# GroupNorm convolution block followed by an expert-choice mixture-of-experts feed-forward layer

A Trainium2 kernel in raw Bass, and a series of changes to it. Each change is traced through the code, then its result is given.

The kernel streams eight batches through SBUF. For each batch it centres and normalises x, applies two pointwise convolutions with a residual add, stores the tokens, and forms gate logits from which every expert picks its eight best tokens. Statistics are summed by TensorE matmuls, finished on VectorE and ScalarE, and spread back over the pixels through the PSUM banks `bc` and `cv`. In the tail the picked rows are gathered, normalised and pooled per expert, sent through the expert layers in two passes (`PASSES`, batches 0 to 5 and 6 to 7), added up where pixels coincide, and scattered to the outputs. Each engine runs its own instruction stream, and counting semaphores such as `bc_used`, `pooled_ready`, `z_done` and `row_ready` order the shared SBUF regions and PSUM banks.

## The inputs

The reference program's inputs, by name, type and shape:

~~~text
x: float32 [8, 64, 128, 128]
L0_conv_gn_w: float32 [64]
L0_conv_gn_b: float32 [64]
L0_conv_w1: float32 [64, 64]
L0_conv_b1: float32 [64]
L0_conv_w2: float32 [64, 64]
L0_conv_b2: float32 [64]
L0_ffn_gate_w: float32 [32, 64]
L0_ffn_gate_b: float32 [32]
L0_ffn_weight1: float32 [32, 65, 256]
L0_ffn_weight2: float32 [32, 257, 64]
~~~

## The kernel

This version passes the check below. Parts that the changes do not touch are left out, as marked.

~~~python
from contextlib import ExitStack
import concourse.bass as bass
from concourse import mybir
F32 = mybir.dt.float32
F32R = mybir.dt.float32r
U32 = mybir.dt.uint32
ALU = mybir.AluOpType
ACT = mybir.ActivationFunctionType
AX = mybir.AxisListType
P = 128
C = 64
HALVES = 2
NB = 8
PIX = 128 * 128
HW = PIX // HALVES
CH = 512
SUB = 256
UN = 2 * CH
NU = HW // UN
NG = NU // 2
NE = 32
K = 8
HID = 256
EPS_C = 1e-6
EPS = 1e-5
GN_GROUP = 8
GATHERS = K * NE // P
PASSES = ((0, 6), (6, 8))
ADDS = ((0, 3), (3, 6), (6, 7), (7, 8))
SCATTERS = tuple((b, g) for b0 in (0, 3) for g in range(2) for b in range(b0, b0 + 3)) + ((6, 0), (7, 0), (6, 1), (7, 1))
PIECES = 4
PIECE = HW // 2 // PIECES
RING = 6
CAND = PIECES * K
MRG = 2 * CAND + PIECES
SQC = 3
C_JOBS = {(0, 0): 0, (0, 1): 1, (0, 2): 2, (1, 0): 3, (2, 0): 4, (2, 1): 5, (2, 2): 6, (3, 0): 7}
S_JOBS = {(4, 0): 0, (4, 1): 1, (4, 2): 2, (5, 0): 3, (5, 1): 4, (5, 2): 5, (6, 0): 6, (6, 1): 7}
L_JOBS = {(1, 1): 0, (1, 2): 1, (3, 1): 2, (3, 2): 3}
E_JOBS = {(7, 1): 0, (7, 2): 1}
M_JOB = (7, 0)
L_UNITS = (0, 1, 4, 5)
VALUES_AT = {1: 0, 2: 1, 3: 2, 4: 3}
PLACES_AT = {2: 0, 3: 1, 4: 2, 5: 3}
EXPLOG_AT = {3: 0, 4: 1, 5: 2, 6: 3}
LATE_ADDS = (6, 7)
DIAGS_AT, PAIR_AT, NORM_AT = (1, 2, 3), (2, 4, 5), (5, 6, 7)
def jobs_of(it):
    p1, tl = it + 1 < NB, 1 <= it <= NB
    jobs = {}
    if p1:
        jobs.update({at: ("C", k) for at, k in C_JOBS.items()})
        jobs.update({at: ("S", k) for at, k in S_JOBS.items()})
    if tl:
        jobs[M_JOB] = ("M", it - 1)
        if it < NB:
            jobs.update({at: ("L", k) for at, k in L_JOBS.items()})
    if it == NB - 1:
        jobs.update({at: ("E", k) for at, k in E_JOBS.items()})
    if it == NB:
        jobs.update({(0, k): ("E", k) for k in (2, 3)})
    return jobs
def job_count(it, kind, k):
    before = sum(len(jobs_of(i)) for i in range(-1, it))
    order = [jobs_of(it)[at] for at in sorted(jobs_of(it))]
    return before + order.index((kind, k)) + 1
def scaled(t, k):
    if t < NB - 1:
        return job_count(t + 1, "L", k)
    return job_count(NB - 1 + k // 2, "E", k)
def mean_count(n, k):
    return k // 2 + 1 if n == 0 else NG + 2 * (n - 1) + k // 4 + 1
def mk_metaformer_kernel(nc, x, gn_w, gn_b, w1T, b1, w2T, b2, gateT, gate_b, e_w1, e_w2, e_b2, *outs):
    ctx = ExitStack()
    with ctx:
        def sb(name, shape, dt=F32):
            return ctx.enter_context(nc.sbuf_tensor(name, shape, dt))
        def banks(name, n=1):
            return ctx.enter_context(nc.psum_tensor(name, [P, n * CH], F32))
        def sem(name):
            return ctx.enter_context(nc.semaphore(name))
# ... lines 82 to 141 left out
        def batches(ap):
            return ap.rearrange("p (b g c) -> p b g c", b=NB, g=GATHERS)
# ... lines 144 to 148 left out
        eb2 = gbd[0:NE, :]
        eq = xs[0][:, HW // 2:HW].rearrange("p (b f i) -> p b f i", b=NB, f=GATHERS)
        late = lg[:, 2 * PIECE:4 * PIECE]
        pool_f = late[0:C + 1, 0:NE * NB + 3 * NB]
        zsq = [eq[:, 6:8].rearrange("p b f i -> p (b f i)"), late[:, CH:2 * CH]]
        diags = [eq[:, 7 - p % 2].rearrange("p f i -> p (f i)") for p in range(3)] + [late[:, 2 * CH:3 * CH]]
        hg = us[1][:, 0:4 * CH]
        ht = us[1][:, 4 * CH:5 * CH]
        eot = us[1][:, 5 * CH:7 * CH]
        zc = us[1][:, 7 * CH:9 * CH].rearrange("p (b g c) -> p b g c", b=NB, g=GATHERS)
        id2 = gcen
        eb2t = w1n[0][:, 0:NE]
        bc, cv = banks("bc", 2), banks("cv", 2)
        tl, st1, st2 = banks("tl", 2), banks("st1"), banks("st2")
        lgp, pt = tl[:, 0:CH], tl[:, CH:2 * CH]
        first_banks = [bc, cv]
        bc_of = [bc[:, 0:CH], bc[:, CH:2 * CH]]
        pc, pd = cv[:, 0:CH], cv[:, CH:2 * CH]
        gn_p = bc[:, 0:2]
        gnb_p = bc[:, 2:3]
        mrg_p = bc[:, CH:CH + 4 * MRG]
        h_banks, add_banks = (st1[:], pt, pd, pc), (lgp, st2[:])
        w_in, x_in = sem("w_in"), [sem(f"x_in{m}") for m in range(NG)]
        const_p, const_v, const_d, const_t = sem("const_p"), sem("const_v"), sem("const_d"), sem("const_t")
        sumx_done, mean_ready, mean_steps = sem("sumx_done"), sem("mean_ready"), sem("mean_steps")
        bc_filled, bc_used = sem("bc_filled"), sem("bc_used")
        sqc_done, sumsq_done = sem("sqc_done"), sem("sumsq_done")
        lnv_done, y0_ready, rstd_steps, rstd_ready = (sem(n) for n in ("lnv_done", "y0_ready", "rstd_steps", "rstd_ready"))
# ... lines 177 to 184 left out
        ln2_steps, rstd2_ready = sem("ln2_steps"), sem("rstd2_ready")
        top_steps, top_ready, expl_done, cnd4_ready = (sem(n) for n in ("top_steps", "top_ready", "expl_done", "cnd4_ready"))
        mrg_steps, bias_ready, tval_done, idx_ready = (sem(n) for n in ("mrg_steps", "bias_ready", "tval_done", "idx_ready"))
        idx_out = sem("idx_out")
        rows_in = [sem("rows_in0"), sem("rows_in1")]
        scattered = [sem(f"scattered{i}") for i in range(len(outs))]
        zero_ready, ht_ready = sem("zero_ready"), sem("ht_ready")
        t2_done = sem("t2_done")
        ln_steps, rvar_ready, rln_done, ry_ready = (sem(n) for n in ("ln_steps", "rvar_ready", "rln_done", "ry_ready"))
        z_ready, pool_done, pooled_ready = (sem(n) for n in ("z_ready", "pool_done", "pooled_ready"))
        ew_in, l1_done, gelu_done, l2_done = (sem(n) for n in ("ew_in", "l1_done", "gelu_done", "l2_done"))
        eo_ready, ob_done, diag_ready = (sem(n) for n in ("eo_ready", "ob_done", "diag_ready"))
        pxr_done, eq_ready, z_done, add_done, row_ready = (
            sem(n) for n in ("pxr_done", "eq_ready", "z_done", "add_done", "row_ready"))
# ... lines 199 to 202 left out
        RSTD_STEPS, GN_STEPS, LN2_STEPS, TOP_STEPS, MRG_STEPS = 4, 7, 5, 11, 11
        def unit(buf, u, ring=NU):
            j = u % ring
            return buf[:, UN * j:UN * (j + 1)]
        def half_chunk(buf, u, h, sl):
            return buf[C * h:C * h + C, UN * u + CH * sl:UN * u + CH * sl + CH]
        bc_l = bc[:].rearrange("p (sl i r) -> p i sl r", sl=2, i=2)
        def place(b, i):
            return PIECE * ((PIECES * b + i) % RING)
        def piece(b, i):
            return lg[:, place(b, i):place(b, i) + PIECE]
        def used(eng, it, kind, k):
            eng.wait_ge(bc_used, job_count(it, kind, k))
        def wait(eng, s, value):
            if value > 0:
                eng.wait_ge(s, value)
        class Steps:
            def __init__(self, eng, s, base):
                self.eng, self.sem, self.base, self.n = eng, s, base, 0
# ... lines 222 to 230 left out
        def _(sp):
            def load(b, m, slot):
                for h in range(HALVES):
                    sp.dma_start(xs[slot][C * h:C * h + C, 2 * UN * m:2 * UN * (m + 1)], x_h[b, h, :, m, :]).then_inc(x_in[m], 16)
            for m in range(NG):
                load(0, m, 0)
            for vec, src in enumerate((gn_w, gn_b, b1, b2)):
                for h in range(HALVES):
                    sp.dma_start(vecs[C * h:C * h + C, vec:vec + 1], src.rearrange("(c a) -> c a", a=1)).then_inc(w_in, 16)
            for g in range(4):
                sp.dma_start(gate_bias[NE * g:NE * g + NE, :], gate_b.rearrange("(e a) -> e a", a=1)).then_inc(w_in, 16)
# ... lines 242 to 278 left out
        def _(pe):
            def sum_group(dst, src, m, ring, first):
                for sub in range(2):
                    for w in range(2):
                        for sl in range(2):
                            c, q, col = 2 * w + sl, 2 * m + sub, UN * ((2 * m + w) % ring) + CH * sl + SUB * sub
                            mm = pe.matmul(dst[32 * c:32 * c + 32], stat_w[:, q, :], src[:, col:col + SUB],
                                           start=first and m == 0 and sub == 0, stop=True, skip_group_check=True)
                return mm
            def conv1(b, par, u):
                if u == 0:
                    pe.wait_ge(w1n_ready, 2 * b + 1)
                wait(pe, x1_done, NU * b + u)
                for h, sl in ((0, 0), (1, 1), (0, 1), (1, 0)):
                    r = slice(C * h, C * h + C)
                    mm = pe.matmul(cv[C * sl:C * sl + C, CH * h:CH * h + CH], w1n[par][r, r], half_chunk(us[par], u, h, sl),
                                   start=True, stop=True)
                mm.then_inc(c_done, 1)
            def conv2(b, u):
                pe.wait_ge(h_done, NU * b + u + 1)
                for sl, h in ((0, 0), (1, 1), (0, 1), (1, 0)):
                    r = slice(C * sl, C * sl + C)
                    mm = pe.matmul(cv[C * h:C * h + C, CH * sl:CH * sl + CH], w2bd[r, r], hid[r, CH * h:CH * h + CH],
                                   start=True, stop=True)
                mm.then_inc(d_done, 1)
            def tokens(b, par, u):
                pe.wait_ge(x1_done, NU * b + u + 1)
                wait(pe, tok_done, NU * b + u)
                wait(pe, lcopy_done, NU * b + u)
                for k in range(8):
                    mm = pe.transpose(tl[:, P * k:P * k + P], unit(xs[par], u)[:, k:UN:8], ident[:])
                mm.then_inc(t_done, 1)
            def logits(b, par, u):
                pe.wait_ge(tok_done, NU * b + u + 1)
                for sl in range(2):
                    for sub in range(2):
                        for h in range(2):
                            c, col = 2 * sub + h, UN * u + CH * sl + SUB * sub
                            mm = pe.matmul(lgp[NE * c:NE * c + NE, SUB * sl:SUB * sl + SUB], gcen[:, NE * h:NE * h + NE],
                                           xs[par][:, col:col + SUB], start=True, stop=True)
                mm.then_inc(e_done, 1)
            def x1_sums(b, par, m):
                if m == 0:
                    wait(pe, var2_ready, b)
                if m == 2 and b == NB - 1:
                    pe.wait_ge(var2_ready, NB)
                pe.wait_ge(x1_done, NU * b + 2 * m + 2)
                sum_group(st2[:, 0:SUB], xs[par], m, NU, True)
            def x1_square_sums(b, m):
                pe.wait_ge(sqx_done, NU * b + 2 * m + 2)
                sum_group(st2[:, SUB:2 * SUB], sqx, m, 2, False).then_inc(grp_done, 1)
            def x_sums(n, m):
                if m == 0:
                    wait(pe, rstd_ready, n)
                pe.wait_ge(x_in[m], 32 * (n + 1))
                mm = sum_group(st1[:, 0:SUB], xs[n % 2], m, NU, True)
                if m % 2 == 1:
                    mm.then_inc(sumx_done, 1)
            def first_x_sums(m):
                pe.wait_ge(x_in[m], 32)
                wait(pe, mean_ready, m)
                sum_group(st2[:, 0:SUB], xs[0], m, NU, True).then_inc(sumx_done, 1)
            def xc_square_sums(n, m):
                pe.wait_ge(sqc_done, NU * n + 2 * m + 2)
                sum_group(st1[:, SUB:2 * SUB], sqc, m, SQC, n == 0).then_inc(sumsq_done, 1)
            def spread_at(it, at):
                if at in jobs_of(it):
                    spread_stat(it, *jobs_of(it)[at])
            def spread_stat(it, kind, k):
                n, t, out = it + 1, it - 1, bc
                if kind == "L" and k == 0:
                    pe.wait_ge(rstd2_ready, t + 1)
                if kind == "L" and k == 2 and it == NB - 1:
                    pe.wait_ge(eq_ready, 1)
                if kind == "E":
                    pe.wait_ge(rstd2_ready, NB + k // 2)
                if kind == "C":
                    pe.wait_ge(mean_ready, mean_count(n, k))
                    if n == 0:
                        pe.wait_ge(const_v, 2)
                if kind == "S" and k == 0:
                    pe.wait_ge(rstd_ready, n + 1)
                if it >= 0 and (kind, k) == jobs_of(it)[min(jobs_of(it))]:
                    pe.wait_ge(w1n_ready, 2 * min(it + 1, NB))
                if it < 0:
                    out = first_banks[k % 2]
                    wait(pe, bc_used, job_count(it, kind, k) - 2)
                else:
                    wait(pe, bc_used, job_count(it, kind, k) - 1)
                if kind == "M":
                    pe.wait_ge(cnd4_ready, k + 1)
                    if it == NB - 1:
                        pe.wait_ge(eq_ready, 3)
                    pe.matmul(mrg_p, fold[:].rearrange("p g e -> p (g e)"), cnd4[:].rearrange("p r c -> p (r c)"),
                              start=True, stop=True).then_inc(bc_filled, 1)
                    return
                for i in range(2):
                    for sl in range(2):
                        if kind in ("L", "E"):
                            u = L_UNITS[k] + 2 * i
                            c, w = 2 * (u % 2) + sl, 4 * C * (u // 2)
                            weights, stat = spread[32 * c:32 * c + 32, w:w + 4 * C:2], rstd2_s
                        else:
                            c, w = 2 * (k % 2) + sl, 2 * C * (2 * (k // 2) + i)
                            weights, stat = spread[32 * c:32 * c + 32, w:w + 2 * C], mean_s if kind == "C" else rstd_s
                        mm = pe.matmul(out[:, CH * sl + SUB * i:CH * sl + SUB * i + SUB], weights,
                                       stat[32 * c:32 * c + 32, :], start=True, stop=True)
                mm.then_inc(bc_filled, 1)
            def norm_sums(n):
                pe.wait_ge(gnred_ready, 2 * (n + 1))
                if n == 0:
                    pe.wait_ge(const_p, 2)
                    pe.wait_ge(w_in, 16 * 18)
                pe.matmul(gn_p, gsel[:], gs[:], start=True, stop=True).then_inc(gnps_done, 1)
            def norm_bias(n):
                pe.wait_ge(gnbias_ready, n + 1)
                pe.matmul(gnb_p, w1bd[:], gt[:, 7:8], start=True, stop=True).then_inc(gnps_done, 1)
            def step(it, s):
                par, n = it % 2, it + 1
# ... lines 398 to 457 left out
            def pool_rows(b0, b1):
                for b in range(b0, b1):
                    for g in range(GATHERS):
                        mm = pe.matmul(pc[0:C, NE * b:NE * b + NE], zs[:, b, g, :], esel[:],
                                       start=(g == 0), stop=(g == GATHERS - 1))
                mm.then_inc(pool_done, 1)
            def spread_pixels(p):
                pe.wait_ge(diag_ready, p + 1)
                pe.wait_ge(bc_used, job_count(7, "L", 1) if p == 0 else job_count(7, "L", 3) if p < 3 else job_count(8, "M", 7))
                wait(pe, eq_ready, p - 1)
                pe.matmul(bc_of[p % 2], ones[:], diags[p], start=True, stop=True).then_inc(pxr_done, 1)
            pe.wait_ge(const_v, 1)
            prologue()
# ... lines 471 to 474 left out
            def experts_in(p):
                pe.wait_ge(z_ready, p + 1)
                if p == 0:
                    pe.wait_ge(x1_done, NU * NB)
                pool_rows(*PASSES[p])
            def experts_up(p):
                pe.wait_ge(pooled_ready, p + 1)
                if p == 0:
                    pe.wait_ge(ebias_ready, 1)
                    pe.wait_ge(tok_done, NU * NB)
                for e in range(NE):
                    grp, slot = e // 4, e % 4
                    mm = pe.matmul(h_banks[grp // 2][32 * slot:32 * slot + 32, HID * (grp % 2):HID * (grp % 2) + HID],
                                   pool_f[:, NB * e:NB * e + 32], ew1[:, e, :], start=True, stop=True, skip_group_check=True)
                    if e % 8 == 7:
                        mm.then_inc(l1_done, 1)
            def experts_turn(p):
                for i in range(4):
                    pe.wait_ge(gelu_done, 4 * p + i + 1)
                    for k in range(4):
                        mm = pe.transpose(h_banks[i][:, P * k:P * k + P], hg[:, CH * i + P * k:CH * i + P * k + P], ident[:])
                    mm.then_inc(t2_done, 1)
            def experts_down(p):
                pe.wait_ge(ht_ready, 4 * p + 4)
                for e in range(0, NE, 2):
                    for k in range(2):
                        for par in range(2):
                            col = 32 * (2 * (e // 4) + k) + NB * ((e + par) % 4)
                            mm = pe.matmul(pd[C * par:C * par + C, NB * (e // 2):NB * (e // 2) + NB], ew2[:, e + par, k, :],
                                           ht[:, col:col + NB], start=(k == 0), stop=(k == 1), skip_group_check=True)
                mm.then_inc(l2_done, 1)
            def expert_rows(p):
                b0, b1 = PASSES[p]
                pe.wait_ge(eo_ready, p + 1)
                for b in range(b0, b1):
                    mm = pe.matmul(pt[:, C * (b - b0):C * (b - b0) + C], eot[:, P * b:P * b + P], id2[:], start=True, stop=True)
                mm.then_inc(ob_done, 1)
            def add_rows(i):
                pe.wait_ge(z_done, i // 2 + 1)
                pe.wait_ge(eq_ready, 3 + i // 2)
                if i < 2:
                    pe.wait_ge(lcopy_done, NU * NB)
                else:
                    pe.wait_ge(row_ready, i - 1)
                for b in range(*ADDS[i]):
                    for g in range(GATHERS):
                        col = GATHERS * C * (b - ADDS[i][0]) + C * g
                        for f in range(GATHERS):
                            mm = pe.matmul(add_banks[i % 2][:, col:col + C], eq[:, b, f, P * g:P * g + P], zc[:, b, f, :],
                                           start=(f == 0), stop=(f == GATHERS - 1))
                mm.then_inc(add_done, 1)
            tokens(NB - 1, 1, NU - 1)
            x1_sums(NB - 1, 1, NG - 1)
            experts_in(0)
            pe.wait_ge(ew_in, 16 * 17)
            for h in range(HALVES):
                mm = pe.matmul(pd[C * h:C * h + C, 0:NE], eb2, ident[0:NE, 0:NE], start=True, stop=True)
            mm.then_inc(pex_done, 1)
            x1_square_sums(NB - 1, NG - 1)
            logits(NB - 1, 1, NU - 1)
            experts_up(0)
            for k in (2, 3):
                spread_stat(NB, "E", k)
            experts_turn(0)
            spread_stat(NB, "M", NB - 1)
            experts_down(0)
            expert_rows(0)
            add_rows(0)
            experts_in(1)
            experts_up(1)
            add_rows(1)
            spread_pixels(3)
            experts_turn(1)
            experts_down(1)
            expert_rows(1)
            for i in (2, 3):
                add_rows(i)
        @block.scalar
        def _(act):
            def rsqrt_start(v, ln, y, eps, ln_done, y_ready, count):
                nc.scalar.activation(ln, v, ACT.Ln, bias=eps).then_inc(ln_done, 1)
                act.wait_ge(ln_done, count)
                nc.scalar.activation(y, ln, ACT.Exp, scale=-0.5).then_inc(y_ready, 1)
            def token_rsqrt(part, b0, b1):
                act.wait_ge(rvar_ready, part + 1)
                n = slice(GATHERS * b0, GATHERS * b1)
                rsqrt_start(tr[:, 1, n], tr[:, 3, n], tr[:, 2, n], 0.0, rln_done, ry_ready, part + 1)
            def relu(b, par, u):
                act.wait_ge(c_done, NU * b + u + 1)
                wait(act, d_done, NU * b + u)
                if u == 0:
                    act.wait_ge(w1n_ready, 2 * (b + 1))
                nc.scalar.activation(hid[:], cv[:], ACT.Relu, bias=b1n[:, par:par + 1]).then_inc(h_done, 1)
            def token_copy(b, u):
                act.wait_ge(t_done, NU * b + u + 1)
                wait(act, stored[u % 2], 16 * ((NU * b + u) // 2))
                nc.scalar.activation(tok[u % 2][:].rearrange("p h t c -> p t h c"),
                                     tl[:].rearrange("p (t h c) -> p t h c", t=8, h=2), ACT.Copy).then_inc(tok_done, 1)
            def logits_copy(b, u):
                act.wait_ge(e_done, NU * b + u + 1)
                i = PIECES * b + u // 2
                if i >= RING:
# ... lines 577 to 599 left out
            def explog(t, i):
                act.wait_ge(top_ready, PIECES * t + i + 1)
                nc.scalar.activation(piece(t, i), piece(t, i), ACT.Exp, bias=nmax[:, i:i + 1],
                                     accum_out=cnd[:, 2 * CAND + i:2 * CAND + i + 1]).then_inc(expl_done, 1)
# ... lines 604 to 673 left out
            ln2_rsqrt(NB)
            merge_exps(NB - 2)
            for i in (0, 1):
                explog(7, i)
            def gelu(p):
                nc.scalar.preload_act_table_set("gelu_and_others")
                for i in range(4):
                    act.wait_ge(l1_done, 4 * p + i + 1)
                    nc.scalar.activation(hg[:, CH * i:CH * i + CH], h_banks[i], ACT.Gelu).then_inc(gelu_done, 1)
            gelu(0)
            nc.scalar.preload_act_table_set("natural_log_exp_and_others")
            for i in (2, 3):
                explog(7, i)
            merge_exps(7)
            token_rsqrt(1, 6, NB)
            gelu(1)
        @block.vector
        def _(dve):
# ... lines 692 to 694 left out
            def use_spread(it, kind, k):
                n, t = it + 1, it - 1
                stat = first_banks[k % 2] if it < 0 else bc
                dve.wait_ge(bc_filled, job_count(it, kind, k))
                if kind == "M":
                    m4 = mrg_p.rearrange("p (r c) -> p r c", r=4)
                    nc.vector.tensor_copy(cval[:].rearrange("p (r k) -> p r k", r=4), m4[:, :, 0:CAND])
                    ins = nc.vector.tensor_copy(mrg[:], m4[:, :, CAND:])
                elif kind in ("L", "E"):
                    u = L_UNITS[k]
                    if kind == "E":
                        t = NB - 1
                    dve.wait_ge(lcopy_done, NU * t + u + 3)
                    lt = lg[:, place(t, u // 2):place(t, u // 2) + 2 * PIECE]
                    lt = lt.rearrange("p (i w sl r) -> p w i sl r", i=2, w=2, sl=2)[:, u % 2]
                    ins = nc.vector.tensor_tensor(lt, lt, bc_l, ALU.mult)
                elif kind == "C":
                    ins = nc.vector.tensor_tensor(unit(us[n % 2], k), unit(xs[n % 2], k), stat[:], ALU.subtract)
                else:
                    ins = nc.vector.tensor_tensor_reduce(unit(us[n % 2], k), unit(us[n % 2], k), stat[:], 1.0, 0.0,
                                                         ALU.mult, ALU.add, gsum[:, k:k + 1])
                ins.then_inc(bc_used, 1)
            def x1(b, par, u):
                dve.wait_ge(d_done, NU * b + u + 1)
                dve.wait_ge(s_done, NU * b + u + 1)
                xu = unit(xs[par], u)
                nc.vector.scalar_tensor_tensor(out=xu, in0=cv[:], scalar=vecs[:, 3:4], in1=xu,
                                               op0=ALU.add, op1=ALU.add).then_inc(x1_done, 1)
            def mean(n, k):
                stat, count = st2 if n == 0 else st1, mean_count(n, k)
                link = Steps(dve, mean_steps, count - 1)
                dve.wait_ge(sumx_done, count)
                link(nc.vector.tensor_copy(hi[:], stat[:, 0:SUB]))
                if k > 0:
# ... lines 729 to 781 left out
                link(nc.vector.tensor_copy(hi[:], tb[:]))
                nc.vector.scalar_tensor_tensor(out=rstd2_s[:], in0=hi[:].bitcast(F32), scalar=second[:], in1=tb[:],
                                               op0=ALU.mult, op1=ALU.add).then_inc(rstd2_ready, 1)
                assert link.n == LN2_STEPS * (f + 1), link.n
            def top_values(t, i):
                link = Steps(dve, top_steps, TOP_STEPS * t + 2 * i)
                for k in range(2 * (i // 2), 2 * (i // 2) + 2):
                    dve.wait_ge(bc_used, scaled(t, k))
                link(nc.vector.max(cnd[:, K * i:K * i + K], piece(t, i)))
            def top_places(t, i):
                link = Steps(dve, top_steps, TOP_STEPS * t + 2 * i + 1)
                link(nc.vector.max_index(top_i[:, K * i:K * i + K], cnd[:, K * i:K * i + K], piece(t, i)))
                nc.vector.tensor_scalar(nmax[:, i:i + 1], cnd[:, K * i:K * i + 1], -1.0, None, ALU.mult).then_inc(top_ready, 1)
            def candidates(t):
                link = Steps(dve, top_steps, TOP_STEPS * t + 2 * PIECES)
                pix = cnd[:, CAND:2 * CAND]
                link(nc.vector.tensor_scalar(top_hi[:], top_i[:], 0xFFFFFF00, None, ALU.bitwise_and))
                link(nc.vector.scalar_tensor_tensor(out=pix, in0=top_i[:], scalar=rowoff[:], in1=top_hi[:],
                                                    op0=ALU.add, op1=ALU.add))
                link(nc.vector.tensor_tensor(pix, pix, pixbase[:], ALU.add))
                assert link.n + 2 * PIECES == TOP_STEPS, link.n
                dve.wait_ge(expl_done, PIECES * (t + 1))
                nc.vector.tensor_tensor(cnd4[:], cnd[:].unsqueeze(1).broadcast_to([P, 4, MRG]),
                                        kmask[:].unsqueeze(2).broadcast_to([P, 4, MRG]), ALU.mult).then_inc(cnd4_ready, 1)
            def merge_pixels(it, m):
                link = Steps(dve, mrg_steps, MRG_STEPS * m)
                used(dve, it, "M", m)
                cpix = mrg[:, :, 0:CAND]
                link(nc.vector.max(fval, cval[:]))
                link(nc.vector.max_index(fpos[:], fval, cval[:]))
                link(nc.vector.tensor_copy(fposf, fpos[:]))
                link(nc.vector.tensor_tensor(gbm[:, 0:1], fval[:, 0:1], gate_bias[:], ALU.add))
                link(nc.vector.tensor_tensor(mine[:], best[:].rearrange("p (a k) -> p a k", k=4),
                                             kmask[:].unsqueeze(1).broadcast_to([P, 2 * GATHERS, 4]), ALU.mult))
                link(nc.vector.tensor_reduce(pick[:], mine[:], AX.X, ALU.add))
                nc.vector.tensor_tensor(gbm[:, 1:2], gate_bias[:], gbm[:, 0:1], ALU.subtract).then_inc(bias_ready, 1)
                for f in range(GATHERS):
                    ins = nc.vector.scalar_tensor_tensor(out=onehot[:, f], in0=iota[:], scalar=pick[:, GATHERS + f:GATHERS + f + 1],
                                                         in1=cpix, op0=ALU.is_equal, op1=ALU.mult)
                link(ins)
                link(nc.vector.tensor_reduce(pxf[:], onehot.rearrange("p f r k -> p f (r k)"), AX.X, ALU.add))
                nc.vector.tensor_copy(idx_all[:, m, :], pxf[:]).then_inc(idx_out, 1)
                nc.vector.tensor_copy(px_all[:, m, :], pxf[:])
                return link
            def merge_values(m, link):
                dve.wait_ge(tval_done, 2 * (m + 1))
                link(nc.vector.tensor_tensor(djunk[:], dexp[:], mrg[:, :, CAND:], ALU.mult))
                link(nc.vector.tensor_reduce(gbm[:, 2:3], djunk[:].rearrange("p r k -> p (r k)"), AX.X, ALU.add))
                link(nc.vector.reciprocal(gbm[:, 3:4], gbm[:, 2:3]))
                nc.vector.tensor_scalar(tv_all[:, m, :], tval[:], gbm[:, 3:4], None, ALU.mult).then_inc(idx_ready, 1)
                assert link.n == MRG_STEPS, link.n
# ... lines 833 to 881 left out
            def token_norm(part, b0, b1, stages=(0, 1, 2)):
                n0, n1 = GATHERS * b0, GATHERS * b1
                shape = [P, n1 - n0, C]
                r = rows_all.rearrange("p b g c -> p (b g) c")[:, n0:n1]
                zz = zs.rearrange("p b g c -> p (b g) c")[:, n0:n1]
                q = zsq[part][:, 0:(n1 - n0) * C].rearrange("p (n c) -> p n c", c=C)
                mean, var, y, a, rs, ws = (tr[:, i, n0:n1] for i in range(6))
                if 0 in stages:
                    dve.wait_ge(rows_in[part], 16 * GATHERS * (b1 - b0))
                    lns(nc.vector.tensor_reduce(mean, r, AX.X, ALU.add))
                    lns(nc.vector.tensor_scalar(mean, mean, 1.0 / C, None, ALU.mult))
                    lns(nc.vector.tensor_tensor(zz, r, mean.unsqueeze(2).broadcast_to(shape), ALU.subtract))
                if 1 in stages:
                    lns(nc.vector.tensor_tensor(q, zz, zz, ALU.mult))
                    lns(nc.vector.tensor_reduce(var, q, AX.X, ALU.add))
                    nc.vector.tensor_scalar(var, var, 1.0 / C, EPS, ALU.mult, ALU.add).then_inc(rvar_ready, 1)
                if 2 in stages:
                    dve.wait_ge(ry_ready, part + 1)
                    newton(lns, var, y, a, 0.0)
                    lns(nc.vector.scalar_tensor_tensor(out=rs, in0=a, scalar=1.5, in1=y, op0=ALU.add, op1=ALU.mult))
                    lns(nc.vector.tensor_tensor(ws, rs, tv_all[:, b0:b1].rearrange("p b g -> p (b g)"), ALU.mult))
                    nc.vector.tensor_tensor(zz, zz, ws.unsqueeze(2).broadcast_to(shape), ALU.mult).then_inc(z_ready, 1)
            def diagonals(p):
                dve.wait_ge(idx_ready, 2 * p + 2)
                pairs = px_all[:, 2 * p:2 * p + 2, :].rearrange("p b g -> p (b g)")
                shape = [P, 2 * GATHERS, P]
                nc.vector.tensor_tensor(diags[p].rearrange("p (n i) -> p n i", i=P), ident[:].unsqueeze(1).broadcast_to(shape),
                                        pairs.unsqueeze(2).broadcast_to(shape), ALU.mult).then_inc(diag_ready, 1)
            def equal_pixels(p):
                dve.wait_ge(pxr_done, p + 1)
                for i, b in enumerate((2 * p, 2 * p + 1)):
                    for f in range(GATHERS):
                        ins = nc.vector.tensor_scalar(eq[:, b, f, :], bc_of[p % 2][:, SUB * i:SUB * i + SUB],
                                                      px_all[:, b, f:f + 1], None, ALU.is_equal)
                ins.then_inc(eq_ready, 1)
                dve.wait_ge(eq_ready, p + 1)
# ... lines 918 to 946 left out
            cs(ins)
            nc.vector.tensor_tensor(cen[:], ident[:], cen[:], ALU.subtract).then_inc(const_v, 1)
            dve.wait_ge(const_v, 2)
            for k in range(NU):
# ... lines 951 to 953 left out
            dve.wait_ge(const_t, 1)
            nc.vector.tensor_copy(gcen[:], lgp[:, 0:C]).then_inc(const_v, 1)
            rstd(0)
            for k in range(NU):
# ... lines 958 to 966 left out
            def pooled(p):
                b0, b1 = PASSES[p]
                dve.wait_ge(pool_done, p + 1)
                if p == 0:
                    dve.wait_ge(zero_ready, 1)
                else:
                    dve.wait_ge(l1_done, 4)
                nc.vector.tensor_copy(pool_f[0:C, 0:NE * NB].rearrange("c (e b) -> c b e", b=NB)[:, b0:b1],
                                      pc[0:C, 0:NE * NB].rearrange("c (b e) -> c b e", b=NB)[:, b0:b1]).then_inc(pooled_ready, 1)
            def turned(p):
                for i in range(4):
                    dve.wait_ge(t2_done, 4 * p + i + 1)
                    nc.vector.tensor_copy(ht[:, P * i:P * i + P].rearrange("p (a b) -> p a b", b=NB),
                                          h_banks[i].rearrange("p (a r) -> p a r", r=32)[:, :, 0:NB]).then_inc(ht_ready, 1)
            def expert_outs(p):
                b0, b1 = PASSES[p]
                dve.wait_ge(l2_done, p + 1)
                for par in range(2):
                    rows, shape = slice(C * par, C * par + C), [C, b1 - b0, 4, NE // 2]
                    e2 = pd[rows, 0:NE // 2 * NB].rearrange("o (e b) -> o b e", b=NB)[:, b0:b1]
                    for k in range(4):
                        ins = nc.vector.tensor_tensor(
                            eot[rows].rearrange("o (b k e) -> o b k e", b=NB, k=4)[:, b0:b1, k, par:NE:2],
                            eb2t[rows, par:NE:2].unsqueeze(1).broadcast_to([C, b1 - b0, NE // 2]), e2, ALU.add)
                ins.then_inc(eo_ready, 1)
            def contributions(p):
                b0, b1 = PASSES[p]
                dve.wait_ge(ob_done, p + 1)
                shape = [P, b1 - b0, GATHERS, C]
                nc.vector.tensor_tensor(zc[:, b0:b1],
                                        pt[:, 0:C * (b1 - b0)].rearrange("p (b c) -> p b c", c=C).unsqueeze(2).broadcast_to(shape),
                                        tv_all[:, b0:b1].unsqueeze(3).broadcast_to(shape), ALU.mult).then_inc(z_done, 1)
            def result_rows(i):
                b0, b1 = ADDS[i]
                dve.wait_ge(add_done, i + 1)
                rv = rows_all[:, b0:b1].rearrange("p b g c -> p (b g c)")
                nc.vector.tensor_tensor(rv, rv, add_banks[i % 2][:, 0:GATHERS * C * (b1 - b0)], ALU.add).then_inc(row_ready, 1)
            pooled(0)
            dve.wait_ge(pex_done, 1)
            nc.vector.tensor_copy(eb2t, pd[:, 0:NE]).then_inc(ebias_ready, 1)
            top_values(7, 0)
            top_places(7, 0)
            ln2_variance(NB)
            top_values(7, 1)
            ln2_rstd(NB)
            top_places(7, 1)
            use_spread(NB, "E", 2)
            merge_values(NB - 2, merging.pop(NB - 2))
            use_spread(NB, "E", 3)
            for i in (2, 3):
                top_values(7, i)
                top_places(7, i)
            turned(0)
            candidates(7)
            lns(nc.vector.tensor_tensor(id2[:], ident[:, 0:C], ident[:, C:P], ALU.add))
            use_spread(NB, "M", NB - 1)
            link = merge_pixels(NB, NB - 1)
            merge_values(NB - 1, link)
            expert_outs(0)
            diagonals(3)
            contributions(0)
            token_norm(1, 6, NB)
            pooled(1)
            result_rows(0)
            result_rows(1)
            equal_pixels(3)
            turned(1)
            expert_outs(1)
            contributions(1)
            for i in (2, 3):
                result_rows(i)
        @block.gpsimd
        def _(pool):
            cp = Steps(pool, pool_steps, 0)
            cp(nc.gpsimd.memset(ident[:], 0.0))
            nc.gpsimd.affine_select(out=ident[:], in_=ident[:], compare_op=ALU.not_equal, fill=1.0, base=0,
                                    pattern=[[-1, P]], channel_multiplier=1).then_inc(const_p, 1)
            nc.gpsimd.iota(iota[:], pattern=[[CAND, 4], [1, CAND]], base=0, channel_multiplier=0, allow_small_or_imprecise_dtypes=True)
            cp(nc.gpsimd.memset(gsel[:], 1.0 / (GN_GROUP * PIX)))
            for h in range(HALVES):
                v = gsel[C * h:C * h + C, :].rearrange("p (a g i) -> p a g i", a=2, g=C // GN_GROUP)
                pat = [[0, 2], [-GN_GROUP, C // GN_GROUP], [0, GN_GROUP]]
                cp(nc.gpsimd.affine_select(out=v, in_=v, compare_op=ALU.is_ge, fill=0.0, base=0, pattern=pat,
                                           channel_multiplier=1))
                pat = [[0, 2], [GN_GROUP, C // GN_GROUP], [0, GN_GROUP]]
                ins = nc.gpsimd.affine_select(out=v, in_=v, compare_op=ALU.is_ge, fill=0.0, base=GN_GROUP - 1, pattern=pat,
                                              channel_multiplier=-1)
            ins.then_inc(const_p, 1)
            def gather(b):
                for q in range(2):
                    pool.wait_ge(stored[q], 16 * (NU // 2) * (b + 1))
                pool.wait_ge(idx_out, b + 1)
                for g in range(GATHERS):
                    nc.gpsimd.indirect_dma_start(
                        rows_all[:, b, g, :], None, outs[b],
                        bass.IndirectOffsetOnAxis(ap=idx_all[:, b, g:g + 1], axis=0)).then_inc(rows_in[b >= 6], 16)
            def add(n, k):
                used(pool, n - 1, "S", k)
                if n == 0 and k == 0:
                    pool.wait_ge(w1n_ready, 2)
                if k in LATE_ADDS:
                    pool.wait_ge(x1_done, NU * n + 2)
                xu, su = unit(xs[n % 2], k), unit(us[n % 2], k)
                nc.gpsimd.tensor_tensor(xu, xu, su, ALU.add).then_inc(s_done, 1)
            pool.wait_ge(const_p, 2)
            for n in range(NB):
                for k in range(NU):
                    add(n, k)
            for b in range(6):
                pool.wait_ge((x1_done, h_done)[b % 2], NU * (NB - 1) + 2 + (b + 1) // 2 + b % 2)
                gather(b)
            pool.wait_ge(expl_done, PIECES * (NB - 1))
            pool.wait_ge(h_done, NU * NB)
            pool.wait_ge(d_done, NU * NB)
            nc.gpsimd.memset(pool_f, 1.0)
            nc.gpsimd.memset(eot, 0.0).then_inc(zero_ready, 1)
            gather(6)
            gather(7)
            before = [0] * len(outs)
            for b, g in SCATTERS:
                pool.wait_ge(row_ready, 1 + [b0 <= b < b1 for b0, b1 in ADDS].index(True))
                wait(pool, scattered[b], 16 * before[b])
                nc.gpsimd.indirect_dma_start(
                    outs[b], bass.IndirectOffsetOnAxis(ap=idx_all[:, b, g:g + 1], axis=0),
                    rows_all[:, b, g, :], None).then_inc(scattered[b], 16)
                before[b] += 1
            for q in range(len(outs)):
                pool.wait_ge(scattered[q], 16 * before[q])
def kernel(x, L0_conv_gn_w, L0_conv_gn_b, L0_conv_w1, L0_conv_b1, L0_conv_w2, L0_conv_b2,
           L0_ffn_gate_w, L0_ffn_gate_b, L0_ffn_weight1, L0_ffn_weight2):
# ... lines 1097 to 1111 left out
    for name, a in ins.items():
        a = np.ascontiguousarray(a)
        arrays[f"in_{name}"] = a
        args.append(nc.dram_tensor(f"in_{name}", a.shape, mybir.dt.from_np(a.dtype), kind="ExternalInput").ap())
    names = [f"out_rows{b}" for b in range(NB)]
    for name in names:
        args.append(nc.dram_tensor(name, (PIX, C), F32, kind="ExternalOutput").ap())
# ... lines 1119 to 1123 left out
~~~

## The check

Each version is built for the chip and then run in the instruction-level simulator with its race detector on. The run must end, and the outputs must be finite and agree with the reference within bounds. A version can fail by a data race (a PSUM bank conflict among them), a semaphore race, a deadlock, NaN or inf, wrong values, a read of memory that it has not written, or a refusal by the build. The simulator fills memory that was never written with NaN and refuses most reads of bytes that still belong to an earlier tile.

## Change 1, to the kernel above

This one passes the check and is taken as given; some later changes start from it.

~~~diff
--- before.py
+++ after.py
@@ -167,7 +167,7 @@
         gn_p = bc[:, 0:2]
         gnb_p = bc[:, 2:3]
         mrg_p = bc[:, CH:CH + 4 * MRG]
-        h_banks, add_banks = (st1[:], pt, pd, pc), (lgp, st2[:])
+        h_banks, add_banks = (st1[:], pt, pd, pc), (st1[:], pc)
         w_in, x_in = sem("w_in"), [sem(f"x_in{m}") for m in range(NG)]
         const_p, const_v, const_d, const_t = sem("const_p"), sem("const_v"), sem("const_d"), sem("const_t")
         sumx_done, mean_ready, mean_steps = sem("sumx_done"), sem("mean_ready"), sem("mean_steps")
@@ -482,6 +482,8 @@
                 if p == 0:
                     pe.wait_ge(ebias_ready, 1)
                     pe.wait_ge(tok_done, NU * NB)
+                else:
+                    pe.wait_ge(row_ready, 2)
                 for e in range(NE):
                     grp, slot = e // 4, e % 4
                     mm = pe.matmul(h_banks[grp // 2][32 * slot:32 * slot + 32, HID * (grp % 2):HID * (grp % 2) + HID],
@@ -509,20 +511,17 @@
                 for b in range(b0, b1):
                     mm = pe.matmul(pt[:, C * (b - b0):C * (b - b0) + C], eot[:, P * b:P * b + P], id2[:], start=True, stop=True)
                 mm.then_inc(ob_done, 1)
-            def add_rows(i):
-                pe.wait_ge(z_done, i // 2 + 1)
-                pe.wait_ge(eq_ready, 3 + i // 2)
-                if i < 2:
-                    pe.wait_ge(lcopy_done, NU * NB)
-                else:
-                    pe.wait_ge(row_ready, i - 1)
-                for b in range(*ADDS[i]):
-                    for g in range(GATHERS):
-                        col = GATHERS * C * (b - ADDS[i][0]) + C * g
-                        for f in range(GATHERS):
-                            mm = pe.matmul(add_banks[i % 2][:, col:col + C], eq[:, b, f, P * g:P * g + P], zc[:, b, f, :],
-                                           start=(f == 0), stop=(f == GATHERS - 1))
-                mm.then_inc(add_done, 1)
+            def add_rows(p):
+                pe.wait_ge(z_done, p + 1)
+                pe.wait_ge(eq_ready, 3 + p)
+                for i in (2 * p, 2 * p + 1):
+                    for b in range(*ADDS[i]):
+                        for g in range(GATHERS):
+                            col = GATHERS * C * (b - ADDS[i][0]) + C * g
+                            for f in range(GATHERS):
+                                mm = pe.matmul(add_banks[i % 2][:, col:col + C], eq[:, b, f, P * g:P * g + P], zc[:, b, f, :],
+                                               start=(f == 0), stop=(f == GATHERS - 1))
+                    mm.then_inc(add_done, 1)
             tokens(NB - 1, 1, NU - 1)
             x1_sums(NB - 1, 1, NG - 1)
             experts_in(0)
@@ -536,19 +535,17 @@
             for k in (2, 3):
                 spread_stat(NB, "E", k)
             experts_turn(0)
-            spread_stat(NB, "M", NB - 1)
             experts_down(0)
             expert_rows(0)
+            spread_stat(NB, "M", NB - 1)
             add_rows(0)
+            spread_pixels(3)
             experts_in(1)
             experts_up(1)
-            add_rows(1)
-            spread_pixels(3)
             experts_turn(1)
             experts_down(1)
             expert_rows(1)
-            for i in (2, 3):
-                add_rows(i)
+            add_rows(1)
         @block.scalar
         def _(act):
             def rsqrt_start(v, ln, y, eps, ln_done, y_ready, count):
@@ -1013,23 +1010,24 @@
             use_spread(NB, "E", 2)
             merge_values(NB - 2, merging.pop(NB - 2))
             use_spread(NB, "E", 3)
-            for i in (2, 3):
-                top_values(7, i)
-                top_places(7, i)
+            lns(nc.vector.tensor_tensor(id2[:], ident[:, 0:C], ident[:, C:P], ALU.add))
+            top_values(7, 2)
+            top_places(7, 2)
             turned(0)
+            top_values(7, 3)
+            top_places(7, 3)
+            expert_outs(0)
             candidates(7)
-            lns(nc.vector.tensor_tensor(id2[:], ident[:, 0:C], ident[:, C:P], ALU.add))
+            contributions(0)
             use_spread(NB, "M", NB - 1)
             link = merge_pixels(NB, NB - 1)
             merge_values(NB - 1, link)
-            expert_outs(0)
             diagonals(3)
-            contributions(0)
+            for i in (0, 1):
+                result_rows(i)
+            equal_pixels(3)
             token_norm(1, 6, NB)
             pooled(1)
-            result_rows(0)
-            result_rows(1)
-            equal_pixels(3)
             turned(1)
             expert_outs(1)
             contributions(1)
@@ -1073,7 +1071,6 @@
                 for k in range(NU):
                     add(n, k)
             for b in range(6):
-                pool.wait_ge((x1_done, h_done)[b % 2], NU * (NB - 1) + 2 + (b + 1) // 2 + b % 2)
                 gather(b)
             pool.wait_ge(expl_done, PIECES * (NB - 1))
             pool.wait_ge(h_done, NU * NB)
~~~

## Change 2, to the kernel above

~~~diff
--- before.py
+++ after.py
@@ -152,7 +152,6 @@
         pool_f = late[0:C + 1, 0:NE * NB + 3 * NB]
         zsq = [eq[:, 6:8].rearrange("p b f i -> p (b f i)"), late[:, CH:2 * CH]]
         diags = [eq[:, 7 - p % 2].rearrange("p f i -> p (f i)") for p in range(3)] + [late[:, 2 * CH:3 * CH]]
-        hg = us[1][:, 0:4 * CH]
         ht = us[1][:, 4 * CH:5 * CH]
         eot = us[1][:, 5 * CH:7 * CH]
         zc = us[1][:, 7 * CH:9 * CH].rearrange("p (b g c) -> p b g c", b=NB, g=GATHERS)
@@ -188,8 +187,7 @@
         idx_out = sem("idx_out")
         rows_in = [sem("rows_in0"), sem("rows_in1")]
         scattered = [sem(f"scattered{i}") for i in range(len(outs))]
-        zero_ready, ht_ready = sem("zero_ready"), sem("ht_ready")
-        t2_done = sem("t2_done")
+        zero_ready = sem("zero_ready")
         ln_steps, rvar_ready, rln_done, ry_ready = (sem(n) for n in ("ln_steps", "rvar_ready", "rln_done", "ry_ready"))
         z_ready, pool_done, pooled_ready = (sem(n) for n in ("z_ready", "pool_done", "pooled_ready"))
         ew_in, l1_done, gelu_done, l2_done = (sem(n) for n in ("ew_in", "l1_done", "gelu_done", "l2_done"))
@@ -211,6 +209,8 @@
             return PIECE * ((PIECES * b + i) % RING)
         def piece(b, i):
             return lg[:, place(b, i):place(b, i) + PIECE]
+        def place_of(e, k):
+            return NB * (2 * e + k)
         def used(eng, it, kind, k):
             eng.wait_ge(bc_used, job_count(it, kind, k))
         def wait(eng, s, value):
@@ -482,26 +482,24 @@
                 if p == 0:
                     pe.wait_ge(ebias_ready, 1)
                     pe.wait_ge(tok_done, NU * NB)
+                b0, b1 = PASSES[p]
                 for e in range(NE):
-                    grp, slot = e // 4, e % 4
-                    mm = pe.matmul(h_banks[grp // 2][32 * slot:32 * slot + 32, HID * (grp % 2):HID * (grp % 2) + HID],
-                                   pool_f[:, NB * e:NB * e + 32], ew1[:, e, :], start=True, stop=True, skip_group_check=True)
-                    if e % 8 == 7:
+                    for k in range(2):
+                        col = place_of(e, k)
+                        mm = pe.matmul(h_banks[e // 16][:, col % SUB + b0:col % SUB + b1], ew1[:, e, P * k:P * k + P], pool_f[:, NB * e + b0:NB * e + b1],
+                                       start=True, stop=True)
+                    if e % 16 == 15:
                         mm.then_inc(l1_done, 1)
-            def experts_turn(p):
-                for i in range(4):
-                    pe.wait_ge(gelu_done, 4 * p + i + 1)
-                    for k in range(4):
-                        mm = pe.transpose(h_banks[i][:, P * k:P * k + P], hg[:, CH * i + P * k:CH * i + P * k + P], ident[:])
-                    mm.then_inc(t2_done, 1)
             def experts_down(p):
-                pe.wait_ge(ht_ready, 4 * p + 4)
+                b0, b1 = PASSES[p]
                 for e in range(0, NE, 2):
+                    if e % 16 == 0:
+                        pe.wait_ge(gelu_done, 2 * p + e // 16 + 1)
                     for k in range(2):
                         for par in range(2):
-                            col = 32 * (2 * (e // 4) + k) + NB * ((e + par) % 4)
-                            mm = pe.matmul(pd[C * par:C * par + C, NB * (e // 2):NB * (e // 2) + NB], ew2[:, e + par, k, :],
-                                           ht[:, col:col + NB], start=(k == 0), stop=(k == 1), skip_group_check=True)
+                            col, out = place_of(e + par, k), NB * (e // 2)
+                            mm = pe.matmul(pd[C * par:C * par + C, out + b0:out + b1], ew2[:, e + par, k, :],
+                                           ht[:, col + b0:col + b1], start=(k == 0), stop=(k == 1), skip_group_check=True)
                 mm.then_inc(l2_done, 1)
             def expert_rows(p):
                 b0, b1 = PASSES[p]
@@ -535,7 +533,6 @@
             experts_up(0)
             for k in (2, 3):
                 spread_stat(NB, "E", k)
-            experts_turn(0)
             spread_stat(NB, "M", NB - 1)
             experts_down(0)
             expert_rows(0)
@@ -544,7 +541,6 @@
             experts_up(1)
             add_rows(1)
             spread_pixels(3)
-            experts_turn(1)
             experts_down(1)
             expert_rows(1)
             for i in (2, 3):
@@ -677,9 +673,12 @@
                 explog(7, i)
             def gelu(p):
                 nc.scalar.preload_act_table_set("gelu_and_others")
-                for i in range(4):
-                    act.wait_ge(l1_done, 4 * p + i + 1)
-                    nc.scalar.activation(hg[:, CH * i:CH * i + CH], h_banks[i], ACT.Gelu).then_inc(gelu_done, 1)
+                b0, b1 = PASSES[p]
+                for i in range(2):
+                    act.wait_ge(l1_done, 2 * p + i + 1)
+                    half, h = (t.rearrange("p (a b) -> p a b", b=NB)[:, :, b0:b1]
+                               for t in (ht[:, SUB * i:SUB * i + SUB], h_banks[i][:, 0:SUB]))
+                    nc.scalar.activation(half, h, ACT.Gelu).then_inc(gelu_done, 1)
             gelu(0)
             nc.scalar.preload_act_table_set("natural_log_exp_and_others")
             for i in (2, 3):
@@ -970,14 +969,9 @@
                 if p == 0:
                     dve.wait_ge(zero_ready, 1)
                 else:
-                    dve.wait_ge(l1_done, 4)
+                    dve.wait_ge(l1_done, 2)
                 nc.vector.tensor_copy(pool_f[0:C, 0:NE * NB].rearrange("c (e b) -> c b e", b=NB)[:, b0:b1],
                                       pc[0:C, 0:NE * NB].rearrange("c (b e) -> c b e", b=NB)[:, b0:b1]).then_inc(pooled_ready, 1)
-            def turned(p):
-                for i in range(4):
-                    dve.wait_ge(t2_done, 4 * p + i + 1)
-                    nc.vector.tensor_copy(ht[:, P * i:P * i + P].rearrange("p (a b) -> p a b", b=NB),
-                                          h_banks[i].rearrange("p (a r) -> p a r", r=32)[:, :, 0:NB]).then_inc(ht_ready, 1)
             def expert_outs(p):
                 b0, b1 = PASSES[p]
                 dve.wait_ge(l2_done, p + 1)
@@ -1016,7 +1010,6 @@
             for i in (2, 3):
                 top_values(7, i)
                 top_places(7, i)
-            turned(0)
             candidates(7)
             lns(nc.vector.tensor_tensor(id2[:], ident[:, 0:C], ident[:, C:P], ALU.add))
             use_spread(NB, "M", NB - 1)
@@ -1030,7 +1023,6 @@
             result_rows(0)
             result_rows(1)
             equal_pixels(3)
-            turned(1)
             expert_outs(1)
             contributions(1)
             for i in (2, 3):
~~~

The change computes the expert hidden layer already transposed, so `gelu` writes `ht` directly and `experts_turn`, `turned` and `hg` go. Two things are to be checked: whether the `ht` columns `experts_down` reads through `place_of` are those `gelu` wrote for that expert, half and batch, and whether `experts_up(1)` overwrites `st1` and `pt` only after `gelu(0)` and `contributions(0)` have read them.

`experts_up` writes half `k` of expert `e` to `h_banks[e // 16][:, col % SUB + b0:col % SUB + b1]` with `col` = 8(2e + k). Sixteen experts, two halves and eight batches make 256 columns, so experts 0 to 15 use columns 0 to 255 of `st1` and 16 to 31 those of `pt`. `gelu` maps column j of bank i to `ht` column 256i + j, for batches `b0:b1` only, and 256i + `col % SUB` is `col` again. `experts_down` reads `ht[:, col + b0:col + b1]` through the same `place_of`, after `gelu_done` 2p + 1 for the first sixteen experts and 2p + 2 for the rest. Each column read is the one written.

`gelu(0)` reads `st1`, then `pt`, raising `gelu_done` to 2. `experts_down(0)` waits for 1 and 2, ahead of `expert_rows(0)` and `experts_up(1)` in the PE stream. `contributions(0)` reads `pt` and itself raises `z_done` to 1, which `add_rows(0)` awaits before `experts_up(1)`. Both banks are read before they are rewritten. `l1_done` now rises by 2 per pass, and the waits in `gelu` and `pooled(1)` use that count.

Verdict: it passes the check.

Result: the version passed the check.

## Change 3, on top of change 1

~~~diff
--- before.py
+++ after.py
@@ -44,7 +44,7 @@
 PLACES_AT = {2: 0, 3: 1, 4: 2, 5: 3}
 EXPLOG_AT = {3: 0, 4: 1, 5: 2, 6: 3}
 LATE_ADDS = (6, 7)
-DIAGS_AT, PAIR_AT, NORM_AT = (1, 2, 3), (2, 4, 5), (5, 6, 7)
+DIAGS_AT, PAIR_AT, NORM_AT = (1, 2, 3), (2, 4, 5), (4, 5, 6)
 def jobs_of(it):
     p1, tl = it + 1 < NB, 1 <= it <= NB
     jobs = {}
@@ -1022,13 +1022,14 @@
             use_spread(NB, "M", NB - 1)
             link = merge_pixels(NB, NB - 1)
             merge_values(NB - 1, link)
+            expert_outs(0)
             diagonals(3)
-            for i in (0, 1):
-                result_rows(i)
-            equal_pixels(3)
+            contributions(0)
             token_norm(1, 6, NB)
             pooled(1)
-            turned(1)
+            result_rows(0)
+            result_rows(1)
+            equal_pixels(3)
             expert_outs(1)
             contributions(1)
             for i in (2, 3):
@@ -1071,6 +1072,7 @@
                 for k in range(NU):
                     add(n, k)
             for b in range(6):
+                pool.wait_ge((x1_done, h_done)[b % 2], NU * (NB - 1) + 2 + (b + 1) // 2 + b % 2)
                 gather(b)
             pool.wait_ge(expl_done, PIECES * (NB - 1))
             pool.wait_ge(h_done, NU * NB)
~~~

The change starts the `NORM_AT` stages one step earlier, restores the wait before the early `gather` calls and rewrites part of the vector engine's tail. Two things are to be checked: whether `ht_ready` reaches the count that `experts_down(1)` waits for, and whether `result_rows(1)` reads its sums from `pc` before `pool_rows` in `experts_in(1)` writes that bank.

`turned(0)` raises `ht_ready` to 4, and the new tail no longer calls `turned(1)`. `experts_down(1)` waits for 4 * 1 + 4 = 8, a count never reached. `experts_in(1)` waits for `z_ready` 2, which `token_norm(1, 6, NB)` now raises ahead of `result_rows(1)`, so `pool_rows` can overwrite `pc` unread. Both faults lie at or behind `token_norm`; an earlier line breaks first.

`contributions(0)` is now called twice, after `candidates(7)` and again after `diagonals(3)`. The first call raises `z_done` to 1, which lets `add_rows(0)` start its matmuls on `zc[:, b, f, :]` for batches 0 to 5, bytes of `us[1]`. The second call writes `zc[:, 0:6]` again and waits only for `ob_done` 1, long reached.

Between the two calls, `use_spread(NB, "M", NB - 1)` waits for a matmul that the PE stream places before `add_rows(0)`. `merge_values` waits for `tval_done`, which `add_rows` does not raise. The first wait on `add_done` is in `result_rows(0)`, later still. VectorE therefore rewrites `zc` while the PE may be reading it.

Verdict: it fails with a data race.

Result: the version failed with a data race.

~~~text
RaceCondition: Single-core race (core 0)
WRITE(us1) without proper synchronization with prior op READ(us1) which is PE instruction #3363, but this WRITE is only synchronized with PE instructions through #3360.
Prior Instruction I-4532 :  PE Matmult out=[dt.float32@st1_set+64:[[512, 128], [1, 64]]] in=[dt.float32@us1_set+3584:[[8192, 128], [1, 64]], dt.float32@xs0_set+4224:[[8192, 128], [1, 128]]] start_tensor_calc=True stop_tensor_calc=False tile_size=(128, 128) tile_position=(0, 0) 
Current Instruction I-7792 : DVE TensorTensor wait:S[ob_done]>=1 out=[dt.float32@us1_set+3584:[[8192, 128], [1, 768]]] in=[dt.float32@tl_set+512:[[1024, 128], [64, 6], [0, 2], [1, 64]], dt.float32@tv_all_set:[[16, 128], [1, 12], [0, 64]]] op=AluOpType.mult  update:S[z_done]++1
~~~

## Change 4, on top of change 1

~~~diff
--- before.py
+++ after.py
@@ -39,12 +39,11 @@
 L_JOBS = {(1, 1): 0, (1, 2): 1, (3, 1): 2, (3, 2): 3}
 E_JOBS = {(7, 1): 0, (7, 2): 1}
 M_JOB = (7, 0)
-L_UNITS = (0, 1, 4, 5)
 VALUES_AT = {1: 0, 2: 1, 3: 2, 4: 3}
 PLACES_AT = {2: 0, 3: 1, 4: 2, 5: 3}
 EXPLOG_AT = {3: 0, 4: 1, 5: 2, 6: 3}
 LATE_ADDS = (6, 7)
-DIAGS_AT, PAIR_AT, NORM_AT = (1, 2, 3), (2, 4, 5), (5, 6, 7)
+DIAGS_AT, PAIR_AT, NORM_AT = (1, 2, 3), (2, 4, 5), (4, 5, 6)
 def jobs_of(it):
     p1, tl = it + 1 < NB, 1 <= it <= NB
     jobs = {}
@@ -285,6 +284,14 @@
                             mm = pe.matmul(dst[32 * c:32 * c + 32], stat_w[:, q, :], src[:, col:col + SUB],
                                            start=first and m == 0 and sub == 0, stop=True, skip_group_check=True)
                 return mm
+            def sum_quarters(dst, src, m, ring, first):
+                for w in range(2):
+                    for sub in range(2):
+                        for sl in range(2):
+                            c, q, col = 2 * sub + sl, 2 * m + w, UN * ((2 * m + w) % ring) + CH * sl + SUB * sub
+                            mm = pe.matmul(dst[32 * c:32 * c + 32], stat_w[:, q, :], src[:, col:col + SUB],
+                                           start=first and m == 0 and w == 0, stop=True, skip_group_check=True)
+                return mm
             def conv1(b, par, u):
                 if u == 0:
                     pe.wait_ge(w1n_ready, 2 * b + 1)
@@ -331,16 +338,16 @@
                 if m == 0:
                     wait(pe, rstd_ready, n)
                 pe.wait_ge(x_in[m], 32 * (n + 1))
-                mm = sum_group(st1[:, 0:SUB], xs[n % 2], m, NU, True)
+                mm = sum_quarters(st1[:, 0:SUB], xs[n % 2], m, NU, True)
                 if m % 2 == 1:
                     mm.then_inc(sumx_done, 1)
             def first_x_sums(m):
                 pe.wait_ge(x_in[m], 32)
                 wait(pe, mean_ready, m)
-                sum_group(st2[:, 0:SUB], xs[0], m, NU, True).then_inc(sumx_done, 1)
+                sum_quarters(st2[:, 0:SUB], xs[0], m, NU, True).then_inc(sumx_done, 1)
             def xc_square_sums(n, m):
                 pe.wait_ge(sqc_done, NU * n + 2 * m + 2)
-                sum_group(st1[:, SUB:2 * SUB], sqc, m, SQC, n == 0).then_inc(sumsq_done, 1)
+                sum_quarters(st1[:, SUB:2 * SUB], sqc, m, SQC, n == 0).then_inc(sumsq_done, 1)
             def spread_at(it, at):
                 if at in jobs_of(it):
                     spread_stat(it, *jobs_of(it)[at])
@@ -374,12 +381,12 @@
                     return
                 for i in range(2):
                     for sl in range(2):
+                        c = 2 * i + sl
                         if kind in ("L", "E"):
-                            u = L_UNITS[k] + 2 * i
-                            c, w = 2 * (u % 2) + sl, 4 * C * (u // 2)
+                            w = 4 * C * k
                             weights, stat = spread[32 * c:32 * c + 32, w:w + 4 * C:2], rstd2_s
                         else:
-                            c, w = 2 * (k % 2) + sl, 2 * C * (2 * (k // 2) + i)
+                            w = 2 * C * k
                             weights, stat = spread[32 * c:32 * c + 32, w:w + 2 * C], mean_s if kind == "C" else rstd_s
                         mm = pe.matmul(out[:, CH * sl + SUB * i:CH * sl + SUB * i + SUB], weights,
                                        stat[32 * c:32 * c + 32, :], start=True, stop=True)
@@ -698,12 +705,10 @@
                     nc.vector.tensor_copy(cval[:].rearrange("p (r k) -> p r k", r=4), m4[:, :, 0:CAND])
                     ins = nc.vector.tensor_copy(mrg[:], m4[:, :, CAND:])
                 elif kind in ("L", "E"):
-                    u = L_UNITS[k]
                     if kind == "E":
                         t = NB - 1
-                    dve.wait_ge(lcopy_done, NU * t + u + 3)
-                    lt = lg[:, place(t, u // 2):place(t, u // 2) + 2 * PIECE]
-                    lt = lt.rearrange("p (i w sl r) -> p w i sl r", i=2, w=2, sl=2)[:, u % 2]
+                    dve.wait_ge(lcopy_done, NU * t + 2 * k + 2)
+                    lt = piece(t, k).rearrange("p (w sl r) -> p w sl r", w=2, sl=2)
                     ins = nc.vector.tensor_tensor(lt, lt, bc_l, ALU.mult)
                 elif kind == "C":
                     ins = nc.vector.tensor_tensor(unit(us[n % 2], k), unit(xs[n % 2], k), stat[:], ALU.subtract)
@@ -782,8 +787,7 @@
                 assert link.n == LN2_STEPS * (f + 1), link.n
             def top_values(t, i):
                 link = Steps(dve, top_steps, TOP_STEPS * t + 2 * i)
-                for k in range(2 * (i // 2), 2 * (i // 2) + 2):
-                    dve.wait_ge(bc_used, scaled(t, k))
+                dve.wait_ge(bc_used, scaled(t, i))
                 link(nc.vector.max(cnd[:, K * i:K * i + K], piece(t, i)))
             def top_places(t, i):
                 link = Steps(dve, top_steps, TOP_STEPS * t + 2 * i + 1)
~~~

The change sums x by `sum_quarters`, makes each spread job cover one unit or one piece, narrows the wait in `top_values` and shifts `NORM_AT`. Two things are to be checked: whether `c` and `w` in `spread_stat` select the rows `sum_quarters` fills for C and S and `sum_group` fills for L and E, and whether `scaled(t, i)` covers all of `piece(t, i)`.

`sum_quarters` puts unit q, sub-block `sub`, slice `sl` into strip 2 * sub + sl. A C or S job k reads strip `c = 2 * i + sl` with `w = 2 * C * k`, so i is `sub` and q is k. `sum_group` uses strip 2 * w + sl and q = 2m + sub. An L or E job k reads strip 2 * i + sl, with i as the unit within the piece, and columns spanning q = 2k and 2k + 1. The rows match. That job multiplies all 1024 columns of `piece(t, k)`, so `scaled(t, i)` covers the piece.

The outputs share banks, though. `out[:, CH * sl + SUB * i:...]` lies in bank `sl` of `bc` (of `cv` for odd k at `it` < 0), while the operands start at partition 32c. At i = 0, sl = 0 the row tile is at 0; at i = 1, sl = 0 it is at 64; both write all 128 partitions of bank 0. In the version it starts from, C and S took `c` from k and `sl` alone, one row tile per bank.

No semaphore stands between these matmuls. The Trainium skill's page "PSUM — Partial Sum Buffer" states that different row tiles may not write one bank and quadrant at the same time. The first C job already collides.

Verdict: it fails with a data race.

Result: the version failed with a data race.

~~~text
PsumBankConflict: PSUM bank conflict (core 0): PE WRITE(bc) and the earlier PE WRITE(bc) both use PSUM bank 0, partitions 0-31, and nothing orders them: the earlier instruction is PE instruction #9 and engine PE is only synchronized with PE instructions through #8. PSUM collision: two Tensor Engine matmuls from different row tiles (stationary operands at SBUF partitions 0 and 64, tiling mode 32x128) write the same PSUM bank quadrant (partitions 0-127 and 0-127) without ordering. The PE array runs different row tiles of one tiling mode concurrently; on trn2 this is NRT error 1004 (PSUM_COLLISION) at 4 or more fp32 columns per matmul and silently wrong sums at 1-2 columns. Order the two with a semaphore wait, or put them on different banks. (neuron-cc's scheduler fences such pairs, in a pass concourse does not run; Tile serializes the accesses to each PSUM bank.)
[cut]
~~~

## Change 5, on top of change 2

~~~diff
--- before.py
+++ after.py
@@ -166,7 +166,7 @@
         gn_p = bc[:, 0:2]
         gnb_p = bc[:, 2:3]
         mrg_p = bc[:, CH:CH + 4 * MRG]
-        h_banks, add_banks = (st1[:], pt, pd, pc), (lgp, st2[:])
+        h_banks, add_banks = (st1, pc), (lgp, st2[:])
         w_in, x_in = sem("w_in"), [sem(f"x_in{m}") for m in range(NG)]
         const_p, const_v, const_d, const_t = sem("const_p"), sem("const_v"), sem("const_d"), sem("const_t")
         sumx_done, mean_ready, mean_steps = sem("sumx_done"), sem("mean_ready"), sem("mean_steps")
@@ -187,7 +187,8 @@
         idx_out = sem("idx_out")
         rows_in = [sem("rows_in0"), sem("rows_in1")]
         scattered = [sem(f"scattered{i}") for i in range(len(outs))]
-        zero_ready = sem("zero_ready")
+        zero_ready, ht_ready = sem("zero_ready"), sem("ht_ready")
+        t2_done = sem("t2_done")
         ln_steps, rvar_ready, rln_done, ry_ready = (sem(n) for n in ("ln_steps", "rvar_ready", "rln_done", "ry_ready"))
         z_ready, pool_done, pooled_ready = (sem(n) for n in ("z_ready", "pool_done", "pooled_ready"))
         ew_in, l1_done, gelu_done, l2_done = (sem(n) for n in ("ew_in", "l1_done", "gelu_done", "l2_done"))
~~~

The change puts the second hidden-layer bank on `pc` instead of `pt`, passes `st1` as a handle and declares `ht_ready` and `t2_done` again. Two things are to be checked: whether `experts_up` writes `pc` only after `pooled` has copied the `pool_rows` result out of it, and whether `experts_in(1)` writes `pc` only after `gelu(0)` has read its half there.

`pool_rows` writes its sums to `pc`, and `pooled(p)` copies batches `b0:b1` of `pc[0:C, 0:NE * NB]` into `pool_f`; that copy carries the increment of `pooled_ready`. `experts_up(p)` begins with `pe.wait_ge(pooled_ready, p + 1)`, and only its experts 16 to 31 write `pc`. In both passes the pooled sums have left the bank before the hidden layer enters it.

The second activation of `gelu(0)` reads batches 0 to 5 of `pc[:, 0:SUB]` and raises `gelu_done` to 2. `experts_down(0)` waits at `e` = 16 for 2 * 0 + 1 + 1 = 2. `experts_in(1)` follows in the PE stream, so its `pool_rows` cannot write `pc` before that read is over. While the activation reads `pc`, `experts_down(0)` may already write `pd`, but `pd` is `cv[:, CH:2 * CH]`, the other 2 KiB bank.

The handle `st1` is only indexed as `[:, ...]`, the form already used for `st2[:, 0:SUB]`. `ht_ready` and `t2_done` have no increment and no wait, so they hold nothing back.

Verdict: it passes the check.

Result: the version passed the check.

## Change 6, on top of change 5

~~~diff
--- before.py
+++ after.py
@@ -166,7 +166,7 @@
         gn_p = bc[:, 0:2]
         gnb_p = bc[:, 2:3]
         mrg_p = bc[:, CH:CH + 4 * MRG]
-        h_banks, add_banks = (st1, pc), (lgp, st2[:])
+        h_banks, add_banks = (st1[:], pt, pd, pc), (st1[:], pc)
         w_in, x_in = sem("w_in"), [sem(f"x_in{m}") for m in range(NG)]
         const_p, const_v, const_d, const_t = sem("const_p"), sem("const_v"), sem("const_d"), sem("const_t")
         sumx_done, mean_ready, mean_steps = sem("sumx_done"), sem("mean_ready"), sem("mean_steps")
~~~

The change sets `h_banks` back to four entries, so the second hidden bank is `pt`, and moves `add_banks` to `st1` and `pc`. Two things are to be checked: whether `experts_up(1)` writes `st1` only after `result_rows(0)` has read the sums of `add_rows(0)`, and whether `add_rows(1)` writes `pc` only after `pooled(1)` has copied it.

`add_rows(0)` now writes columns 0 to 383 of `st1`: three batches, two groups, 64 channels. `result_rows(0)` reads them after `add_done` 1. In the PE stream `experts_in(1)` and `experts_up(1)` follow `add_rows(0)`; they wait for `z_ready` 2 and `pooled_ready` 2, and neither waits for `row_ready`. On VectorE `pooled(1)` stands immediately ahead of `result_rows(0)`, so `pooled_ready` reaches 2 before the sums have been read.

The first matmul of `experts_up(1)`, `e` = 0 and `k` = 0, then writes `st1[:, 6:8]` over all 128 partitions while VectorE may be reading columns 0 to 383. The Trainium skill's page "PSUM — Partial Sum Buffer" says two engines on one bank and quadrant collide whatever the bytes. Here the bytes overlap too: columns 6 and 7 hold sums of batch 0.

`add_rows(1)` comes after `experts_up(1)` in the PE stream, so `pooled_ready` 2 has been awaited and `pooled(1)` has copied `pc`. That place holds. The unordered pair on `st1` remains, a bank conflict between the PE write and the VectorE read.

Verdict: it fails with a data race.

Result: the version failed with a data race.

~~~text
PsumBankConflict: PSUM bank conflict (core 0): PE WRITE(st1) and the earlier DVE READ(st1) both use PSUM bank 6, partitions 0-31, and nothing orders them: the earlier instruction is DVE instruction #891 and engine PE is only synchronized with DVE instructions through #890. Two engines may not access one 2048-byte PSUM bank within the same 32-partition quadrant at the same time, reads included and whether or not their bytes overlap (here partitions 0-127 on DVE and 0-127 on PE): the bank is one single-ported RAM per partition and the hardware does not arbitrate. On trn2 the NEFF runs to completion and NRT reports TRAINIUM_NC_ERROR_TYPE_PSUM_COLLISION (NRT_EXEC_COMPLETED_WITH_ERR, code 1004), a colliding read can return corrupted data and a colliding Activation or DVE write is mostly dropped; measured for every pairing of a PE write, an Activation read or write and a DVE read or write in one block, clean across quadrants and across banks. Order the two with a semaphore wait, or put them on different banks. (neuron-cc's scheduler fences such pairs, in a pass concourse does not run; Tile serializes the accesses to each PSUM bank.)
[cut]
~~~
